# A change to a kernel

A Trainium2 kernel in raw Bass. Each change is traced through the code before it is run; then its result is given, and at the end why.

## The inputs

The reference program's inputs, by name, type and shape:

~~~text
x: float32 [16, 112, 256]
ctx_1024: float32 [16, 375, 256]
mask_Bx1xS2_ik1: int32 [16, 1, 375]
L0_xattn_Wq: float32 [256, 256]
L0_xattn_bq: float32 [256]
L0_xattn_Wk: float32 [256, 256]
L0_xattn_bk: float32 [256]
L0_xattn_Wv: float32 [256, 256]
L0_xattn_bv: float32 [256]
L0_xattn_Wo: float32 [256, 256]
L0_xattn_bo: float32 [256]
L0_xattn_g0: float32 [256]
L0_xattn_beta0: float32 [256]
L0_ffn_gate_w: float32 [256, 8]
L0_ffn_gate_b: float32 [8]
L0_ffn_rw1: float32 [8, 256, 512]
L0_ffn_rb1: float32 [8, 512]
L0_ffn_rw2: float32 [8, 256, 512]
L0_ffn_rb2: float32 [8, 512]
L0_ffn_rw3: float32 [8, 512, 256]
L0_ffn_rb3: float32 [8, 256]
L0_ffn_sw1: float32 [2, 256, 512]
L0_ffn_sb1: float32 [2, 512]
L0_ffn_sw2: float32 [2, 256, 512]
L0_ffn_sb2: float32 [2, 512]
L0_ffn_sw3: float32 [2, 512, 256]
L0_ffn_sb3: float32 [2, 256]
L1_xattn_Wq: float32 [256, 256]
L1_xattn_Wk: float32 [256, 256]
L1_xattn_Wv: float32 [256, 256]
L1_xattn_Wo: float32 [256, 256]
L1_ffn_W: float32 [256, 256]
L1_ffn_b: float32 [256]
L1_ffn_V_r: float32 [256, 32]
L1_ffn_C: float32 [256, 32]
~~~

## The kernel

This version passes the check below. Parts that the changes do not touch are left out, as marked.

~~~python
from contextlib import ExitStack
import concourse.bass as bass
from concourse import mybir
F32 = mybir.dt.float32
BF16 = mybir.dt.bfloat16
I32 = mybir.dt.int32
ALU = mybir.AluOpType
AX_X = mybir.AxisListType.X
ACT = mybir.ActivationFunctionType
P = 128
B, S, D = 16, 112, 256
K = 375
KC = 125
NKC = K // KC
KP = (NKC - 1) * KC + P
C = D // P
G = 4
NG = B // G
GS = G * S
E, SE, H = 8, 2, 512
HM = H // P
NH, HD = 16, 16
# ... lines 23 to 25 left out
DONE = tuple((2 * (i + 1) * GS + E * (P - 1)) // P for i in range(NG))
NTILE = DONE[-1]
SEG = NG * E
NV = 10
EPS = 1e-5
NEG = -1e9
class Count:
# ... lines 33 to 37 left out
    def now(self):
        return self.turn * self.per + (self.base + self.n)
# ... lines 40 to 43 left out
def first_layer(nc, ctx, stages, then, dram, x_res, xh_moe, weight1, weight2, slots, expert_row, row_base, weights, mhalf, ps, bank, ident, ones, tiles_ready, scattered, new_semaphore, pool_semaphore, block):
    def sb(name, shape, dt=F32):
        return ctx.enter_context(nc.sbuf_tensor(name, shape, dt))
    def sem(name):
        return new_semaphore(name)
    rw1, rw2, rw3 = weights
    (ctxT, ctxn, mask_i, drop, keep, sc, scm, probs, pT, uT, qT, xhT, xh), (wk1, wv1, cT, ka, kr, va), (sw1, sw2, sw3, gluT) = stages
    add = drop
# ... lines 52 to 69 left out
    stat = sb("stat", [S, G, 6])
    mv = sb("mv", [S, G, 2])
    rstd = sb("rstd", [S, G])
# ... lines 73 to 82 left out
    before = sb("before", [S, S])
    lower = sb("lower", [S, E, E])
    steps = sb("steps", [S, NT_E])
    tiles = sb("tiles", [S, NTILE])
    region = sb("region", [P, E])
    partition = sb("partition", [P, 1])
    zeros = sb("zeros", [P, D])
# ... lines 90 to 99 left out
    slot = gates
# ... lines 101 to 105 left out
    ntile = sb("ntile", [S, NG, E])
    prod = sb("prod", [S, NG, E, E])
# ... lines 108 to 114 stand in the diff
    row_of = sb("row_of", [S, NG, E])
    at_first = sb("at_first", [S, SEG + 1])
# ... lines 117 to 123 stand in the diff
    s = {n: sem(n) for n in (
        "qk_in", "fold_in", "ident_in", "x_in0", "x_in1", "x_in2", "x_in3", "small_in", "wk1_in", "wv1_in", "shared_in", "route_in",
# ... lines 126 to 136 left out
    U = SE * HM
# ... lines 138 to 142 left out
    def _(sp):
# ... lines 144 to 147 left out
        def load_context(i, j):
            b = i * G + j
            sp.dma_start(ctxT[:, j, :, :], dram["ctx_t"][b].rearrange("(c p) k -> p c k", p=P)).then_inc(s[f"ctx_in{j}"], 16)
            sp.dma_start(ctxn[:, j, :, :], dram["ctx"][b].rearrange("(c p) d -> p c d", p=KC)).then_inc(s[f"ctx_in{j}"], 16)
# ... lines 152 to 188 left out
        for dst, name in ((before, "before"), (iota, "iota"), (lower, "lower"), (steps, "steps"), (tiles, "tiles"), (region, "region"), (partition, "partition")):
# ... lines 190 to 221 left out
    def _(pool):
# ... lines 223 to 255 left out
        pool.memset(va[:], 1.0).then_inc(s["va_ready"], 1)
        pool.memset(zeros[:], 0.0).then_inc(s["zeros_ready"], 1)
        pool.wait_ge(s["small_in"], 16 * 6)
# ... lines 259 to 267 stand in the diff
        for i in range(NG):
            if i + 1 < NG:
# ... lines 270 to 272 left out
                for j in range(1, G):
                    mask((i + 1) * G + j)
# ... lines 275 to 290 stand in the diff
        second["gpsimd"](pool, n)
    @block.vector
    def _(v):
        V, done = nc.vector, s["dve"]
        n = Count()
        def mean_var(what, i, src):
            for j in range(G):
                V.bn_stats(stat[:, j, :], src(j)).then_inc(done, 1)
# ... lines 299 to 322 left out
        def scores(b):
            j = b % G
            v.wait_ge(s["s_ps"], b + 1)
            v.wait_ge(s["keep_ready"], b + 1)
            if b >= 2:
                v.wait_ge(s["p_ready"], b - 1)
            V.scalar_tensor_tensor(sc[:, b % 2, :], bank[4 + b % 2][0:S, 0:K], cq[:, j:j + 1], keep[:, j, :],
                                   ALU.add, ALU.mult).then_inc(s["s_read"], 1)
            v.wait_ge(s["s_read"], b + 1)
            V.tensor_tensor_reduce(out=scm[:, b % 2, :], in0=sc[:, b % 2, :], in1=add[:, j, :], scale=1.0,
                                   scalar=-3e38, op0=ALU.add, op1=ALU.max, accum_out=mx[:, j:j + 1]).then_inc(done, 1)
            v.wait_ge(done, n())
            V.tensor_scalar(nmx[:, j:j + 1], mx[:, j:j + 1], -1.0, None, ALU.mult).then_inc(s["max_ready"], 1)
# ... lines 336 to 357 left out
        def scaled(i, at):
# ... lines 359 to 363 left out
        def added(i, at):
# ... lines 365 to 373 left out
        def glu(i, m):
            v.wait_ge(s["silu_ready"], i * U + (m + 1))
            if i and m == 0:
                v.wait_ge(s["sh_ps"], i * G)
            V.scalar_tensor_tensor(gluT[:, m, :], bank[up_in(i, m)[1]][:, 0:GS], sb12[:, 1, m:m + 1], silu[:, m % 2, :],
                                   ALU.add, ALU.mult).then_inc(s["glu_ready"], 1)
# ... lines 380 to 460 left out
        def tiles_counted():
# ... lines 462 to 472 left out
            V.tensor_tensor(prod[:], lower[:].unsqueeze(1).to_broadcast([S, NG, E, E]),
                            ntile[:].unsqueeze(2).to_broadcast([S, NG, E, E]), ALU.mult).then_inc(done, 1)
            v.wait_ge(done, n())
            V.tensor_reduce(before_e[:], prod[:], axis=AX_X, op=ALU.add).then_inc(done, 1)
            v.wait_ge(done, n())
            V.tensor_tensor(first[:, 0:SEG].rearrange("p (g e) -> p g e", e=E), before_e[:],
                            before_g[:, 0:NG].unsqueeze(2).to_broadcast([S, NG, E]), ALU.add).then_inc(done, 1)
# ... lines 480 to 527 stand in the diff
            v.wait_ge(done, n())
            V.tensor_tensor(moves[:, k, :], moves[:, k, :], slot_f[:, k, :], ALU.add).then_inc(done, 1)
            v.wait_ge(done, n())
            V.tensor_copy(slots[:, k, :], moves[:, k, :]).then_inc(done, 1)
            n()
# ... lines 533 to 640 left out
        shared_out(i - 1, 3)
# ... lines 642 to 657 stand in the diff
        second["vector"](v, n)
    @block.scalar
    def _(a):
        A = nc.scalar.activation
# ... lines 662 to 696 left out
        def values(b):
# ... lines 698 to 768 left out
    def _(t):
        mm = nc.tensor.matmul
# ... lines 771 to 794 left out
        def scores(b):
            i, j = divmod(b, G)
            t.wait_ge(s[f"ctx_in{j}"], (i + 1) * 32)
            if b >= 2:
                t.wait_ge(s["s_read"], b - 1)
            for c in range(C):
                last = mm(bank[4 + b % 2][0:S, 0:K], qT[:, c, j * S:(j + 1) * S], ctxT[:, j, c, 0:K], start=c == 0, stop=c == C - 1)
            last.then_inc(s["s_ps"], 1)
# ... lines 803 to 866 left out
        def values(b):
# ... lines 868 to 993 left out
        t.wait_ge(s["v_ready"], NV)
# ... lines 995 to 998 left out
def routed_experts(nc, tensors, dram, expert_row, row_base, weights, ps, bank, ident, always, tiles_ready, scattered, new_semaphore, pool_semaphore):
# ... lines 1000 to 1006 stand in the diff
    s.update({n: pool_semaphore("c_" + n) for n in ("y_out0", "y_out1", "rb3_in0", "rb3_in1")})
    xg, yscr = dram["xg"], dram["yscr"]
    LAST = NTILE - 1
    def sync(sp):
        sp.wait_ge(tiles_ready, 2)
# ... lines 1012 to 1038 left out
    def vector(v, beside):
        V = nc.vector
        def front(n):
# ... lines 1042 to 1044 left out
            V.tensor_tensor(h1[:, q, :], bank[1 + 2 * q], rb12[:, q, 0:H], ALU.add).then_inc(s["h1_ready"], 1)
            v.wait_ge(s["p2_ps"], n + 1)
# ... lines 1047 to 1053 stand in the diff
                v.wait_ge(s[f"y_out{q}"], n // 2 * 16)
            v.wait_ge(s[f"rb3_in{q}"], (n // 2 + 1) * 16)
            v.wait_ge(s["y_ps"], n + 1)
            V.tensor_tensor(y[:, q, :], bank[6][:, 0:D], rb3[:, q, :], ALU.add).then_inc(s["y_ready"], 1)
# ... lines 1058 to 1063 left out
    def scalar(a, beside):
        A = nc.scalar.activation
        def rowsT_out(n):
            a.wait_ge(s["rT_ps"], n + 1)
            A(rowsT[:, n % 2, :], bank[0][:, 0:C * P], ACT.Copy).then_inc(s["rT_ready"], 1)
        def gT_out(n):
            a.wait_ge(s["gT_ps"], n + 1)
# ... lines 1071 to 1077 stand in the diff
        for n in range(LAST):
            if n + 2 < NTILE:
# ... lines 1080 to 1084 left out
    def tensor(t, beside):
        mm = nc.tensor.matmul
# ... lines 1087 to 1094 left out
        def up(n):
# ... lines 1096 to 1098 left out
            for k, (w, sign) in enumerate(((rw1, "p1_ps"), (rw2, "p2_ps"))):
                for c in range(C):
                    last = mm(bank[1 + 2 * q + k], rowsT[:, q, c * P:(c + 1) * P], w[:, e, c, :], start=c == 0, stop=c == C - 1)
                last.then_inc(s[sign], 1)
        def hidden_T(n):
# ... lines 1104 to 1110 stand in the diff
            e = t.value_load(expert_row[0:1, n:n + 1], min_val=0, max_val=E - 1)
            t.wait_ge(s["gT_ready"], n + 1)
            if n:
                t.wait_ge(s["y_ready"], n)
            for m in range(HM):
                last = mm(bank[6][:, 0:D], gT[:, q, m * P:(m + 1) * P], rw3[:, e, m, :], start=m == 0, stop=m == HM - 1)
            last.then_inc(s["y_ps"], 1)
# ... lines 1118 to 1132 left out
def second_layer(nc, tensors, first, routed, dram, out, x_res, weight1, weight2, slots, mhalf, ps, bank, ident, new_semaphore, pool_semaphore):
# ... lines 1134 to 1146 stand in the diff
    s.update({n: first[n] for n in ("mv_ready", "rstd_ready", "T_ps", "T_ready", "dve", "pool", "cT_in0", "cT_in1", "cT_in2", "wv1_in",
                                    "va_ready", "v_ps", "v_ready", "v_out0", "v_out1", "k_out0", "k_out1")})
# ... lines 1149 to 1152 left out
    TN = 2 * NG * C
    EARLY = NG - 1
# ... lines 1155 to 1168 left out
    def late_load(b):
        return B + b - NV
    def load_key_copies(eng, b, part):
        first_copy, n = ((0, 3), (3, 2), (5, 1))[part]
        eng.dma_start(kst[b % 4][first_copy * HD:(first_copy + n) * HD, :, :].rearrange("p h t -> p (h t)"),
                      kscr[b].rearrange("s (d g) x -> (s d) (g x)", d=HD)[0:n * HD, :]).then_inc(s[f"k_in{b % 4}"], 16)
# ... lines 1175 to 1182 stand in the diff
            eng.wait_ge(s["q_out"], i * 16)
        eng.tensor_copy(qa[:, 0, :, :], qr[:]).then_inc(s["q2_ready"], 1)
        eng.wait_ge(s["q2_ready"], 3 * i + 1)
        eng.tensor_tensor(qr[:], qr[:], qa[:, 0, :, :], ALU.subtract).then_inc(s["q2_ready"], 1)
    def split_rest(eng, i):
        eng.wait_ge(s["q2_ready"], 3 * i + 2)
# ... lines 1189 to 1226 stand in the diff
            if b + 1 < B:
                maxima(b + 1)
# ... lines 1229 to 1243 left out
    def gather(pool, i, j):
        b = i * G + j
        for q in range(2):
            pool.wait_ge(routed[f"y_out{q}"], (DONE[i] + 1 - q) // 2 * 16)
        if i:
            pool.wait_ge(s["mixed"], 2 * (b - G + 1))
        for k in range(2):
# ... lines 1251 to 1262 stand in the diff
                for k in range(2):
                    pool.wait_ge(s["scaled"], 2 * j + k + 1)
# ... lines 1265 to 1274 stand in the diff
            gather(pool, i, j)
        combine(i)
# ... lines 1277 to 1298 left out
    def combined(v, i, j):
        b = i * G + j
        v.wait_ge(s[f"y_in{j}"], (i + 1) * 32)
        for k, w in enumerate((weight1, weight2)):
            if k:
                v.wait_ge(s["mixed"], 2 * b + 1)
            v.scalar_tensor_tensor(x_res[:, b, :], yg[:, j, k, :], w[:, b:b + 1], x_res[:, b, :], ALU.mult, ALU.add).then_inc(s["mixed"], 1)
    def vector_beside(v, n, m):
        if m == 13:
            v.tensor_copy(identb[:], ident[:]).then_inc(s["identb_ready"], 1)
# ... lines 1309 to 1326 stand in the diff
            v.wait_ge(s["s_ps"], b * 8 + (g + 1))
            V.tensor_reduce(mxh[:, 2 * g:2 * g + 2], ps[0:S, 2 * (g % 2):2 * (g % 2) + 2, 0:K], axis=AX_X, op=ALU.max).then_inc(s["s_max"], 1)
        def negated_parts(b):
            base, slot = b * 4, b % 2
            v.wait_ge(s["s_max"], b * 8 + 8)
            if b >= 2:
                v.wait_ge(s["mT_ps"], b - 1)
            V.tensor_scalar(mparts[:, slot, 0, :], mxh[:], -1.0, None, ALU.mult).then_inc(s["m_ready"], 1)
            v.wait_ge(s["m_ready"], base + 1)
            V.scalar_tensor_tensor(mr[:, slot, :], mxh[:], -1.0, mparts[:, slot, 0, :], ALU.mult, ALU.subtract).then_inc(s["m_ready"], 1)
            v.wait_ge(s["m_ready"], base + 2)
            V.tensor_copy(mparts[:, slot, 1, :], mr[:, slot, :]).then_inc(s["m_ready"], 1)
            v.wait_ge(s["m_ready"], base + 3)
            V.tensor_tensor(mparts[:, slot, 2, :], mr[:, slot, :], mparts[:, slot, 1, :], ALU.subtract).then_inc(s["m_ready"], 1)
# ... lines 1341 to 1344 left out
            V.tensor_copy(mT[:, b % 2, :], ps[0:3 * NH, 0, 0:S // 2].bitcast(BF16)).then_inc(s["mT_ready"], 1)
# ... lines 1346 to 1356 left out
        def results(i):
            v.wait_ge(s["bf_added"], i + 1)
            for j in range(G):
# ... lines 1360 to 1362 left out
                V.tensor_tensor(res[:, j, :], o_of(j), x_res[:, i * G + j, :], ALU.add).then_inc(s["res_ready"], 1)
        for g in range(8):
            maximum(0, g)
        negated_parts(0)
        for g in range(2):
            maximum(1, g)
# ... lines 1369 to 1377 stand in the diff
            if ahead_of:
                maximum(b + 2, 0)
# ... lines 1380 to 1412 left out
    def query_out(a, i, m, at):
        a.wait_ge(s["q_ps"], i * C + (m + 1))
        if m == 0 and i:
            a.wait_ge(s["q3_ready"], i)
        nc.scalar.activation(qr[:, m, :], at[:, 0:GS], ACT.Copy, scale=0.25).then_inc(s["q1_ready"], 1)
    def chunk_out(a, what, i, c, at):
        a.wait_ge(s["T_ps"], TN + TURNS[what, i] * C + (c + 1))
        nc.scalar.activation(xhT[:, c, :], at[:, 0:GS], ACT.Copy).then_inc(s["T_ready"], 1)
    def store_queries(a, i):
        a.wait_ge(s["q3_ready"], i + 1)
        a.dma_start(qscr[i].rearrange("s p x -> p s x"), qa[:].rearrange("p s c t -> p s (c t)")).then_inc(s["q_out"], 16)
# ... lines 1424 to 1430 stand in the diff
            a.wait_ge(first["sh_read"], B)
            for q in range(2):
                a.wait_ge(s[f"k_out{q}"], B // 2 * 16)
                a.wait_ge(s[f"v_out{q}"], NV // 2 * 16)
        if 3 <= m < 6:
            dst, name = ((vrT, "vr_t"), (cfT, "cf_t"), (wf, "wf_t"))[m - 3]
            a.dma_start(dst[:], dram[name].rearrange("(c p) n -> p c n", p=P) if dst is wf else dram[name]).then_inc(s["weights_in"], 16)
        elif 6 <= m < 8:
            dst, name = ((wq1, "wq1_t"), (wo1, "wo1_t"))[m - 6]
# ... lines 1440 to 1475 stand in the diff
        def scaled(i, js):
            for j in js:
                b = i * G + j
                a.wait_ge(s[f"y_in{j}"], (i + 1) * 32)
                for k, w in enumerate((weight1, weight2)):
                    A(yg[:, j, k, :], yg[:, j, k, :], ACT.Copy, scale=w[:, b:b + 1]).then_inc(s["scaled"], 1)
        def exps(b, q):
            for k in range(NKC):
                a.wait_ge(s["st_ps"], (b * 4 + q) * NKC + (k + 1))
                A(pT[:, q % 2, k, :], bank[4 + k][0:KC, 0:QUAD * S], ACT.Exp).then_inc(s["p_ready"], 1)
        def keep_outputs(b):
# ... lines 1487 to 1515 stand in the diff
            exps(b, 1)
            if b in (G, 2 * G):
                load_queries(a, b // G + 1)
# ... lines 1519 to 1534 left out
    def chunk_over(t, src, c, at):
        for j in range(G):
            last = nc.tensor.transpose(at[:, j * S:(j + 1) * S], src[:, j, c * P:(c + 1) * P], ident[0:S, 0:S])
        last.then_inc(s["T_ps"], 1)
    def query_half(t, m, at):
        for c in range(C):
            last = nc.tensor.matmul(at[:, 0:GS], wq1[:, c, m * P:(m + 1) * P], xhT[:, c, :], start=c == 0, stop=c == C - 1)
        last.then_inc(s["q_ps"], 1)
    def tensor_beside(t, m, part):
        if m == 12 and part == 0:
            t.wait_ge(s["weights_in"], 16 * 6)
            for c in range(C):
# ... lines 1547 to 1553 stand in the diff
                        t.wait_ge(s["q1_ready"], i * C)
                    else:
                        t.wait_ge(s["wf_ready"], 1)
# ... lines 1557 to 1563 stand in the diff
                    t.wait_ge(s["q1_ready"], i * C + 1)
                query_half(t, part, bank[7])
    def tensor(t):
        mm = nc.tensor.matmul
        def late_values(b):
            m = late_load(b)
            lo, hi = late_banks(b)
            t.wait_ge(s[f"cT_in{m % 3}"], (m // 3 + 1) * 16)
            if b == NV:
# ... lines 1573 to 1583 stand in the diff
            for c in range(C):
                chunk_over(t, src, c, bank[c])
        def queries(i):
            t.wait_ge(s["T_ready"], TN + TURNS["q", i] * C + C)
            for m in range(C):
                query_half(t, m, bank[2 + m])
        def project(what, i, w, sign):
            t.wait_ge(s["T_ready"], TN + TURNS[what, i] * C + C)
            for j in range(G):
                for c in range(C):
                    last = mm(o_of(j), xhT[:, c, j * S:(j + 1) * S], w[:, c, :], start=c == 0, stop=c == C - 1)
                last.then_inc(s[sign], 1)
        def scores(b, g):
# ... lines 1597 to 1610 stand in the diff
            i, j = divmod(b, G)
            for k in range(NKC):
                if b or q:
# ... lines 1614 to 1626 stand in the diff
        def outputs_T(b):
            t.wait_ge(s["outT_ready"], b + 1)
# ... lines 1629 to 1645 stand in the diff
            scores(1, g)
        t.wait_ge(s["identb_ready"], 1)
# ... lines 1648 to 1657 stand in the diff
            what, i = blocks_in(b)
            ahead_of = b + 2 < B
            def score(g):
                if ahead_of:
# ... lines 1662 to 1668 stand in the diff
            score(0)
            score(1)
# ... lines 1671 to 1673 left out
            if b + 1 < B:
                t.wait_ge(s["s_max"], (b + 2) * 8 + 1 if ahead_of else (b + 2) * 8)
# ... lines 1676 to 1730 left out
def build_program(nc, dram, outs):
    with ExitStack() as ctx, ExitStack() as semaphores:
        def sb(name, shape, dt=F32):
            return ctx.enter_context(nc.sbuf_tensor(name, shape, dt))
# ... lines 1735 to 1739 left out
        bank = [ps[:, k, :] for k in range(8)]
        ident = sb("ident", [P, P])
# ... lines 1742 to 1747 left out
        expert_row = sb("expert_row", [1, NTILE], I32)
        row_base = sb("row_base", [1, NTILE], I32)
        always, tiles_ready, scattered = sem("always"), sem("tiles_ready"), sem("scattered")
        nc.sync.sem_inc(always, 1)
        dram = dict(dram)
        for name, shape, dt in (
                ("xg", [ROWS, D], F32), ("yscr", [NTILE * P, D], F32), ("kscr", [B, 3, P, C * KP], BF16),
                ("vscr", [B, KC, NKC * NH * (HD + 1)], F32), ("qscr", [NG, 3, P, C * GS], BF16)):
# ... lines 1756 to 1763 stand in the diff
        with ExitStack() as lent:
# ... lines 1765 to 1775 left out
        sw1, sw2, xh_moe, sw3, gluT = named(lent, (
            ("sw1", [P, SE, C, H], F32), ("sw2", [P, SE, C, H], F32), ("xh_moe", [S, B, D], F32), ("sw3", [P, SE, HM, D], F32),
# ... lines 1778 to 1791 stand in the diff
                                         ps, bank, ident, sem, sem)
        block = ctx.enter_context(nc.Block())
        first_layer(nc, lent, (attention, projected, (sw1, sw2, sw3, gluT)), then, dram, x_res, xh_moe, weight1, weight2,
                    slots, expert_row, row_base, weights, mhalf, ps, bank, ident, ones, tiles_ready, scattered, sem, sem, block)
def lay_out(inputs):
# ... lines 1797 to 1800 left out
    ctx_t = np.zeros((B, D, KP), np.float32)
# ... lines 1802 to 1807 left out
    out["wv1_t"], out["wo1_t"] = (t(a[x1 + n]) for n in ("Wv", "Wo"))
# ... lines 1809 to 1816 stand in the diff
    out["steps"] = np.tile(P * np.arange(NT_E, dtype=np.float32), (S, 1))
    out["region"] = np.tile(REGION * np.arange(E, dtype=np.float32), (P, 1))
    out["partition"] = np.arange(P, dtype=np.float32)[:, None]
    out["tiles"] = np.tile(np.arange(NTILE, dtype=np.float32), (S, 1))
# ... lines 1821 to 1834 left out
    dram = {name[3:]: nc.dram_tensor(name, a.shape, mybir.dt.from_np(a.dtype), kind="ExternalInput").ap()
            for name, a in arrays.items()}
# ... lines 1837 to 1840 left out
~~~

## The check

Each version is built for the chip and then run in the instruction-level simulator with its race detector on. The run must end, and the outputs must be finite and agree with the reference within bounds. A version can fail by a data race, a semaphore race, a deadlock, NaN or inf, wrong values, a read of memory that it has not written, or a refusal by the build. The simulator fills memory that was never written with NaN and refuses most reads of bytes that still belong to an earlier tile.

## Change 1, to the kernel above

~~~diff
--- before.py
+++ after.py
@@ -108,7 +108,7 @@
     before_e = sb("before_e", [S, NG, E])
     before_g = sb("before_g", [S, NG + 1])
     first = sb("first", [S, SEG + 1])
-    started = sb("started", [S, SEG, NTILE])
+    started = sb("started", [S, NTILE, SEG])
     begun = sb("begun", [S, NTILE])
     wraps = sb("wraps", [S, NTILE])
     expert_f = sb("expert_f", [S, NTILE])
@@ -117,7 +117,7 @@
     jump = sb("jump", [S, SEG])
     base_f = sb("base_f", [S, NTILE])
     shift = sb("shift", [S, NTILE])
-    behind, within = started[:, 0:B, :], started[:, B:2 * B, :]
+    behind, within = (started[:].rearrange("p t e -> p (t e)")[:, k * B * NTILE:(k + 1) * B * NTILE].rearrange("p (b t) -> p b t", b=B) for k in range(2))
     moves = sb("moves", [S, 2, B])
     pad_f = sb("pad_f", [P, E])
     pads = sb("pads", [P, E], I32)
@@ -259,9 +259,9 @@
         pool.tensor_tensor(sb3_b[:, 0, :], sb3_b[:, 0, :], sb3_b[:, 1, :], ALU.add).then_inc(s["sb3_ready"], 1)
         pool.wait_ge(s["sb3_ready"], 1)
         pool.tensor_scalar(sb3_b[:, 0, :], sb3_b[:, 0, :], 1.0 / SE, None, ALU.mult).then_inc(s["sb3_ready"], 1)
-        def scatter(i):
+        def scatter(i, batches=range(G)):
             pool.wait_ge(s["slots_ready"], i + 1)
-            for b in range(i * G, (i + 1) * G):
+            for b in (i * G + j for j in batches):
                 for k in range(2):
                     pool.indirect_dma_start(out=dram["xg"], out_offset=bass.IndirectOffsetOnAxis(ap=places[0:S, k, b:b + 1], axis=0),
                                             in_=xh_moe[:, b, :], in_offset=None).then_inc(scattered, 16)
@@ -275,16 +275,22 @@
                 if i:
                     power("x", i + 1)
             else:
-                scatter(i - 1)
+                scatter(i - 1, range(2))
             power("a", i)
+            if i + 1 == NG:
+                scatter(i - 1, range(2, G))
             power("h", i)
             add_bias(i)
             if 1 <= i < NG - 1:
                 scatter(i - 1)
-        scatter(NG - 1)
+        for j in range(G):
+            pool.wait_ge(s["p12_ps"], (NG - 1) * U + j + 1)
+            scatter(NG - 1, (j,))
         pool.wait_ge(s["zeros_ready"], 1)
         pool.wait_ge(s["pads_ready"], 1)
         for e in range(E):
+            if e % 2 == 0:
+                pool.wait_ge(s["p12_ps"], (NG - 1) * U + G + e // 2 + 1)
             pool.indirect_dma_start(out=dram["xg"], out_offset=bass.IndirectOffsetOnAxis(ap=pads[:, e:e + 1], axis=0),
                                     in_=zeros[:], in_offset=None).then_inc(scattered, 16)
         experts["gpsimd"](pool, lambda m: second["gpsimd_beside"](pool, n, m))
@@ -480,48 +486,51 @@
             V.tensor_copy(first[:, SEG:], before_g[:, NG:]).then_inc(done, 1)
             n()
             n()
+        def segments_begun():
+            v.wait_ge(done, n.now())
+            V.tensor_tensor(started[:], tiles[:].unsqueeze(2).to_broadcast([S, NTILE, SEG]),
+                            first[:, 1:].unsqueeze(1).to_broadcast([S, NTILE, SEG]), ALU.is_ge).then_inc(done, 1)
+            v.wait_ge(done, n())
+            V.tensor_reduce(begun[:], started[:], axis=AX_X, op=ALU.add).then_inc(done, 1)
+            n()
         def experts_of_tiles():
-            v.wait_ge(done, n.now())
-            V.tensor_tensor(started[:], tiles[:].unsqueeze(1).to_broadcast([S, SEG, NTILE]),
-                            first[:, 1:].unsqueeze(2).to_broadcast([S, SEG, NTILE]), ALU.is_ge).then_inc(done, 1)
-            v.wait_ge(done, n())
-            V.tensor_reduce(begun[:], started[:].rearrange("p e t -> p t e"), axis=AX_X, op=ALU.add).then_inc(done, 1)
-            V.tensor_reduce(wraps[:], started[:, E - 1::E, :].rearrange("p g t -> p t g"), axis=AX_X, op=ALU.add).then_inc(done, 1)
+            V.tensor_reduce(wraps[:], started[:, :, E - 1::E], axis=AX_X, op=ALU.add).then_inc(done, 1)
             n()
-            v.wait_ge(done, n())
-            V.scalar_tensor_tensor(expert_f[:], wraps[:], -float(E), begun[:], ALU.mult, ALU.add).then_inc(done, 1)
-            v.wait_ge(done, n())
-            V.tensor_copy(expert_row[:], expert_f[0:1, :]).then_inc(tiles_ready, 1)
-        def rows_of_segments():
             V.scalar_tensor_tensor(row_of[:], upto[:, 0:NG, :], float(P), region[0:S, :].unsqueeze(1).to_broadcast([S, NG, E]),
                                    ALU.mult, ALU.add).then_inc(done, 1)
             v.wait_ge(done, n())
+            V.scalar_tensor_tensor(expert_f[:], wraps[:], -float(E), begun[:], ALU.mult, ALU.add).then_inc(done, 1)
             V.scalar_tensor_tensor(at_first[:, 0:SEG], first[:, 0:SEG], -float(P), row_of[:].rearrange("p g e -> p (g e)"),
                                    ALU.mult, ALU.add).then_inc(done, 1)
             V.tensor_scalar(at_first[:, SEG:], first[:, SEG:], -float(P), float(E * REGION), ALU.mult, ALU.add).then_inc(done, 1)
-            n()
-            v.wait_ge(done, n())
+            n(2)
+            v.wait_ge(done, n())
+            V.tensor_copy(expert_row[:], expert_f[0:1, :]).then_inc(tiles_ready, 1)
             V.tensor_tensor(jump[:], at_first[:, 1:], at_first[:, 0:SEG], ALU.subtract).then_inc(done, 1)
             n()
         def rows_of_tiles():
             v.wait_ge(done, n.now())
-            V.tensor_tensor(started[:], started[:], jump[:].unsqueeze(2).to_broadcast([S, SEG, NTILE]), ALU.mult).then_inc(done, 1)
-            v.wait_ge(done, n())
-            V.tensor_reduce(base_f[:], started[:].rearrange("p e t -> p t e"), axis=AX_X, op=ALU.add).then_inc(done, 1)
-            v.wait_ge(done, n())
+            V.tensor_tensor(started[:], started[:], jump[:].unsqueeze(1).to_broadcast([S, NTILE, SEG]), ALU.mult).then_inc(done, 1)
+            v.wait_ge(done, n())
+            V.tensor_reduce(base_f[:], started[:], axis=AX_X, op=ALU.add).then_inc(done, 1)
+            n()
+        def moves_of_tiles():
+            v.wait_ge(done, n.now())
             V.scalar_tensor_tensor(base_f[:], tiles[:], float(P), base_f[:], ALU.mult, ALU.add).then_inc(done, 1)
             v.wait_ge(done, n())
             V.tensor_copy(row_base[:], base_f[0:1, :]).then_inc(tiles_ready, 1)
             V.scalar_tensor_tensor(shift[:], tiles[:], float(P), base_f[:], ALU.mult, ALU.subtract).then_inc(done, 1)
             n()
-        def slots_of_outputs(k):
+        def tiles_behind(k):
             v.wait_ge(done, n.now())
             V.tensor_tensor(behind, slot_f[:, k, :].unsqueeze(2).to_broadcast([S, B, NTILE]),
                             base_f[:].unsqueeze(1).to_broadcast([S, B, NTILE]), ALU.subtract).then_inc(done, 1)
             v.wait_ge(done, n())
             V.scalar_tensor_tensor(within, behind, float(P), shift[:].unsqueeze(1).to_broadcast([S, B, NTILE]),
                                    ALU.is_lt, ALU.mult).then_inc(done, 1)
-            v.wait_ge(done, n())
+            n()
+        def slots_of_outputs(k):
+            v.wait_ge(done, n.now())
             V.scalar_tensor_tensor(within, behind, 0.0, within, ALU.is_ge, ALU.mult).then_inc(done, 1)
             v.wait_ge(done, n())
             V.tensor_reduce(moves[:, k, :], within, axis=AX_X, op=ALU.add).then_inc(done, 1)
@@ -642,16 +651,22 @@
         rows_behind()
         tiles_counted()
         keys(15)
-        for m in range(U):
-            glu(i, m)
-            if m == 2:
-                experts_of_tiles()
-            elif m == 3:
-                rows_of_segments()
-            elif m == 4:
-                rows_of_tiles()
-            elif m in (5, 6):
-                slots_of_outputs(m - 5)
+        glu(i, 0)
+        segments_begun()
+        glu(i, 1)
+        experts_of_tiles()
+        glu(i, 2)
+        rows_of_tiles()
+        glu(i, 3)
+        moves_of_tiles()
+        tiles_behind(0)
+        glu(i, 4)
+        slots_of_outputs(0)
+        glu(i, 5)
+        tiles_behind(1)
+        glu(i, 6)
+        slots_of_outputs(1)
+        glu(i, 7)
         for j in range(G):
             shared_out(i, j)
         experts["vector"](v, lambda m: second["vector_beside"](v, n, m))
@@ -1000,7 +1015,7 @@
     def sem(name):
         return new_semaphore(name)
     rw1, rw2, rw3 = weights
-    h1, h2, act1, glu, rows, rowsT, rb12, rb3, y, gT = tensors
+    h1, h2, rows, rowsT, rb12, rb3, y, gT = tensors
     s = {n: sem("c_" + n) for n in (
         "rows_in0", "rows_in1", "rT_ps", "rT_ready", "p1_ps", "p2_ps", "h1_ready", "silu_ready", "h2_ready",
         "glu_ready", "gT_ps", "gT_ready", "y_ps", "y_ready", "bias_in0", "bias_in1")}
@@ -1047,7 +1062,7 @@
             V.tensor_tensor(h2[:, q, :], bank[2 + 2 * q], rb12[:, q, H:2 * H], ALU.add).then_inc(s["h2_ready"], 1)
             v.wait_ge(s["silu_ready"], n + 1)
             v.wait_ge(s["h2_ready"], n + 1)
-            V.tensor_tensor(glu[:, q, :], act1[:, q, :], h2[:, q, :], ALU.mult).then_inc(s["glu_ready"], 1)
+            V.tensor_tensor(h2[:, q, :], h1[:, q, :], h2[:, q, :], ALU.mult).then_inc(s["glu_ready"], 1)
         def back(n):
             q = n % 2
             if n >= 2:
@@ -1071,7 +1086,7 @@
             A(gT[:, n % 2, :], bank[5], ACT.Copy).then_inc(s["gT_ready"], 1)
         def silu(n):
             a.wait_ge(s["h1_ready"], n + 1)
-            A(act1[:, n % 2, :], h1[:, n % 2, :], ACT.Silu).then_inc(s["silu_ready"], 1)
+            A(h1[:, n % 2, :], h1[:, n % 2, :], ACT.Silu).then_inc(s["silu_ready"], 1)
         rowsT_out(0)
         rowsT_out(1)
         silu(0)
@@ -1104,7 +1119,7 @@
             q = n % 2
             t.wait_ge(s["glu_ready"], n + 1)
             for m in range(HM):
-                last = nc.tensor.transpose(bank[5][:, m * P:(m + 1) * P], glu[:, q, m * P:(m + 1) * P], ident[:])
+                last = nc.tensor.transpose(bank[5][:, m * P:(m + 1) * P], h2[:, q, m * P:(m + 1) * P], ident[:])
             last.then_inc(s["gT_ps"], 1)
         def down(n):
             q = n % 2
@@ -1134,13 +1149,13 @@
     DEPTH = 3 * 2 * HD
     QUAD = 4
     yscr, kscr, vscr, qscr = (dram[n] for n in ("yscr", "kscr", "vscr", "qscr"))
-    ((wv1, cT, qst, vt, va, kst_2, kst_3, pT, outT, heads, res, mxh, mr, mparts, mT, rec),
-     (wq1, wo1, wf, vrT, cfT, bf_b, identb, stat, mv, rstd, yg, xh, xhT, qa, qr, kst_0, kst_1)) = tensors
-    kst = (kst_0, kst_1, kst_2, kst_3)
+    ((cT_1, cT_2, kst_1, vt, qst_1, kst_2, kst_3, va, pT, outT, heads, res, mxh, mr, mparts, mT, rec),
+     (wq1, wo1, wf, vrT, cfT, bf_b, identb, stat, mv, rstd, yg, xh, xhT, qa, qr, kst_0, qst_0, wv1, cT_0)) = tensors
+    kst, qst, cT = (kst_0, kst_1, kst_2, kst_3), (qst_0, qst_1), (cT_1, cT_0, cT_2)
     s = {n: new_semaphore("d_" + n) for n in (
-        "weights_in", "wf_ps", "wf_ready", "identb_ready", "below_in", "scaled", "added", "mixed", "xh_ready",
+        "weights_in", "wf_ps", "wf_ready", "identb_ready", "below_ready", "scaled", "added", "mixed", "xh_ready",
         "q_ps", "q1_ready", "q2_ready", "q3_ready", "q_out", "qs_in0", "qs_in1",
-        "k_in0", "k_in1", "k_in2", "k_in3", "v_in0", "v_in1", "s_ps", "s_max", "m_ready", "mT_ps", "mT_ready", "clear",
+        "k_in0", "k_in1", "k_in2", "k_in3", "v_in0", "v_in1", "s_ps", "s_max", "m_ready", "mT_ps", "mT_ready", "clear", "ones_ready",
         "mrow_in0", "mrow_in1", "st_ps", "p_ready", "pv_ps", "outT_ready", "out_ps", "heads_ready", "o_ps", "x3_ready", "bf_added",
         "f_ps", "res_ready", "res_out0", "res_out1", "res_out2", "res_out3")}
     s.update({n: pool_semaphore("d_" + n) for n in ("y_in0", "y_in1", "y_in2", "y_in3")})
@@ -1175,8 +1190,15 @@
     def load_keys(eng, b):
         for part in range(3):
             load_key_copies(eng, b, part)
-    def load_ones(eng, b):
-        eng.dma_start(kst[b][DEPTH:P, :, :].rearrange("p h t -> p (h t)").bitcast(F32), dram["one_rows"]).then_inc(s[f"k_in{b}"], 16)
+    def load_context(eng, b):
+        m = late_load(b)
+        eng.dma_start(cT[m % 3][:], dram["ctx_t"][b].rearrange("(c p) k -> p c k", p=P)).then_inc(s[f"cT_in{m % 3}"], 16)
+    def ones_below(pool, b):
+        pool.memset(kst[b][DEPTH:P, :, :].rearrange("p h t -> p (h t)"), 1.0).then_inc(s["ones_ready"], 1)
+        pool.wait_ge(s["ones_ready"], b + 1)
+    def zeros_below(pool, slot):
+        pool.memset(qst[slot][DEPTH:P, :, :].rearrange("p h t -> p (h t)"), 0.0).then_inc(s["below_ready"], 1)
+        pool.wait_ge(s["below_ready"], slot + 1)
     def split_queries(eng, i):
         eng.wait_ge(s["q1_ready"], (i + 1) * C)
         if i:
@@ -1189,38 +1211,31 @@
         eng.tensor_copy(qa[:, 1, :, :], qr[:]).then_inc(s["q2_ready"], 1)
         eng.wait_ge(s["q2_ready"], 3 * i + 3)
         eng.tensor_tensor(qa[:, 2, :, :], qr[:], qa[:, 1, :, :], ALU.subtract).then_inc(s["q3_ready"], 1)
+        eng.wait_ge(s["q3_ready"], i + 1)
     def since(m):
         return [(i, m - DONE[i]) for i in range(EARLY)]
     def sync(sp):
-        def load_context(b):
-            m = late_load(b)
-            sp.dma_start(cT[:, m % 3, :, :], dram["ctx_t"][b].rearrange("(c p) k -> p c k", p=P)).then_inc(s[f"cT_in{m % 3}"], 16)
         def load_values(b):
             sp.dma_start(vt[:, b % 2, :, :, :].rearrange("p c h d -> p (c h d)"), vscr[b]).then_inc(s[f"v_in{b % 2}"], 16)
-        def no_rows(slot):
-            sp.dma_start(qst[DEPTH:P, slot, :, :].rearrange("p h t -> p (h t)").bitcast(F32), dram["no_rows"]).then_inc(s["below_in"], 16)
         def maxima(b):
             i, j = divmod(b, G)
             sp.wait_ge(s["mT_ready"], b + 1)
-            sp.wait_ge(s["below_in"], 2 * 16)
+            sp.wait_ge(s["below_ready"], min(i, 1) + 1)
             for k in range(3):
-                sp.dma_start(qst[DEPTH + k:DEPTH + k + 1, i % 2, :, j * S:(j + 1) * S], mT[k * NH:(k + 1) * NH, b % 2, :]).then_inc(s[f"mrow_in{b % 2}"], 16)
+                sp.dma_start(qst[i % 2][DEPTH + k:DEPTH + k + 1, :, j * S:(j + 1) * S], mT[k * NH:(k + 1) * NH, b % 2, :]).then_inc(s[f"mrow_in{b % 2}"], 16)
         def results(i):
             for j in range(G):
                 sp.wait_ge(s["res_ready"], i * G + (j + 1))
                 sp.dma_start(out[i * G + j], res[:, j, :]).then_inc(s[f"res_out{j}"], 16)
         sp.wait_ge(routed["p2_ps"], NTILE)
-        sp.dma_start(wv1[:], dram["wv1_t"].rearrange("(c p) n -> p c n", p=P)).then_inc(s["wv1_in"], 16)
-        load_context(NV)
-        load_context(NV + 1)
-        no_rows(0)
-        load_context(NV + 2)
+        load_keys(sp, 1)
+        load_context(sp, NV + 1)
+        load_context(sp, NV + 2)
         load_values(0)
-        no_rows(1)
-        load_values(1)
         for b in range(NV, NV + 3):
             sp.wait_ge(s["v_ps"], b + 1)
-            load_context(b + 3)
+            load_context(sp, b + 3)
+        load_values(1)
         maxima(0)
         for b in range(B):
             i, j = divmod(b, G)
@@ -1251,12 +1266,20 @@
             pool.indirect_dma_start(out=yg[:, j, k, :], out_offset=None, in_=yscr[0:DONE[i] * P, :],
                                     in_offset=bass.IndirectOffsetOnAxis(ap=slots[0:S, k, b:b + 1], axis=0)).then_inc(s[f"y_in{j}"], 16)
     def gpsimd_beside(pool, n, m):
+        if m == 4:
+            ones_below(pool, 0)
+        elif m == 6:
+            zeros_below(pool, 0)
         for i, t in since(m):
             if 1 <= t <= 2:
                 for j in range(2 * (t - 1), 2 * t):
                     gather(pool, i, j)
-            elif t == 3:
+            elif t == 5:
                 rstd_of(pool, n, NORMS["q", i])
+            elif t == 10 and i + 1 < EARLY:
+                split_queries(pool, i)
+            elif t == 11 and i + 1 < EARLY:
+                split_rest(pool, i)
     def gpsimd(pool, n):
         def combine(i):
             for j in range(G):
@@ -1265,10 +1288,14 @@
                     if k:
                         pool.wait_ge(s["added"], 2 * j + k)
                     pool.tensor_tensor(x_res[:, i * G + j, :], x_res[:, i * G + j, :], yg[:, j, k, :], ALU.add).then_inc(s["added"], 1)
-        pool.wait_ge(routed["y_ready"], NTILE)
-        pool.memset(va[:, :, :, :, HD:HD + 1], 1.0).then_inc(s["va_ready"], 1)
+        ones_below(pool, 1)
+        ones_below(pool, 2)
         split_queries(pool, EARLY - 1)
         split_rest(pool, EARLY - 1)
+        ones_below(pool, 3)
+        zeros_below(pool, 1)
+        pool.memset(va[:, :, :, :, HD:HD + 1], 1.0).then_inc(s["va_ready"], 1)
+        pool.wait_ge(s["va_ready"], 2)
         i = NG - 1
         for j in range(G):
             pool.wait_ge(s["p_ready"], (2 * j + 2) * NKC)
@@ -1309,18 +1336,14 @@
             v.wait_ge(s["wf_ps"], 1)
             v.tensor_tensor(wf[:], wf[:], bank[7].rearrange("p (c n) -> p c n", c=C), ALU.add).then_inc(s["wf_ready"], 1)
         for i, t in since(m):
-            if 2 <= t <= 3:
-                for j in range(2 * (t - 2), 2 * (t - 1)):
+            if 3 <= t <= 4:
+                for j in range(2 * (t - 3), 2 * (t - 2)):
                     combined(v, i, j)
-            if t == 3:
+            elif t == 5:
                 v.wait_ge(s["mixed"], (i + 1) * 2 * G)
                 mean_var(v, n, i)
-            elif t == 4:
+            elif t == 6:
                 normalized(v, i, NORMS["q", i])
-            elif t == 7 and i + 1 < EARLY:
-                split_queries(v, i)
-            elif t == 8 and i + 1 < EARLY:
-                split_rest(v, i)
     def vector(v, n):
         V, done = nc.vector, s["dve"]
         def maximum(b, g):
@@ -1369,9 +1392,9 @@
         turned(0)
         for g in range(2, 8):
             maximum(1, g)
+        negated_parts(1)
         v.wait_ge(s["v_ready"], B)
         V.memset(bank[7][:], 0.0).then_inc(s["clear"], 1)
-        negated_parts(1)
         for b in range(B):
             what, i = blocks_in(b)
             ahead_of = b + 2 < B
@@ -1424,7 +1447,7 @@
     def load_queries(a, i):
         a.wait_ge(s["q_out"], (i + 1) * 16)
         for r, k in enumerate((0, 0, 0, 1, 1, 2)):
-            a.dma_start(qst[r * HD:(r + 1) * HD, i % 2, :, :].rearrange("p h t -> p (h t)"),
+            a.dma_start(qst[i % 2][r * HD:(r + 1) * HD, :, :].rearrange("p h t -> p (h t)"),
                         qscr[i, k].rearrange("(d g) x -> d (g x)", d=HD)).then_inc(s[f"qs_in{i % 2}"], 16)
     def scalar_beside(a, m):
         if m == 3:
@@ -1440,36 +1463,30 @@
             a.dma_start(dst[:], dram[name].rearrange("(c p) n -> p c n", p=P)).then_inc(s["weights_in"], 16)
         elif m == 8:
             a.dma_start(bf_b[:], dram["bf"].rearrange("(o n) -> o n", o=1).to_broadcast([S, D])).then_inc(s["weights_in"], 16)
-        elif 9 <= m < 17:
-            b, part = divmod(m - 9, 4)
-            if part < 3:
-                load_key_copies(a, b, part)
-            else:
-                load_ones(a, b)
+        elif 9 <= m < 12:
+            load_key_copies(a, 0, m - 9)
+        elif m == 12:
+            a.dma_start(wv1[:], dram["wv1_t"].rearrange("(c p) n -> p c n", p=P)).then_inc(s["wv1_in"], 16)
+        elif m == 13:
+            load_context(a, NV)
         for i, t in since(m):
-            if t == 5:
+            if t == 7:
                 for c in range(C):
                     chunk_out(a, "q", i, c, bank[7])
-            elif t == 6:
+            elif t == 8:
                 for h in range(C):
                     query_out(a, i, h, bank[7])
-            elif t == 9:
+            elif t == 12:
                 store_queries(a, i)
-        if m == NTILE - 1:
-            a.wait_ge(routed["p2_ps"], NTILE)
-            load_queries(a, 0)
+            elif t == 14 and i == 0:
+                load_queries(a, 0)
     def scalar(a):
         A = nc.scalar.activation
         def late_values(b):
             lo, hi = late_banks(b)
-            if b == NV:
-                a.wait_ge(s["va_ready"], 2)
             a.wait_ge(s["v_ps"], b + 1)
             A(va[:, b - NV, 0:2, :, 0:HD], bank[lo][0:KC, :].rearrange("p (c h d) -> p c h d", c=2, d=HD), ACT.Copy)
             A(va[:, b - NV, 2, :, 0:HD], bank[hi][0:KC, 0:D].rearrange("p (h d) -> p h d", d=HD), ACT.Copy).then_inc(s["v_ready"], 1)
-        def store_values(b):
-            a.wait_ge(s["v_ready"], b + 1)
-            a.dma_start(vscr[b], va[:, b - NV, :, :, :].rearrange("p c h d -> p (c h d)")).then_inc(s[f"v_out{b % 2}"], 16)
         def turned_over(what, i):
             for c in range(C):
                 chunk_out(a, what, i, c, bank[c])
@@ -1487,29 +1504,27 @@
             a.wait_ge(s["pv_ps"], b + 1)
             A(outT[:].rearrange("p q t -> p (q t)"), bank[7][:, 0:GS], ACT.Copy).then_inc(s["outT_ready"], 1)
         def load_values(b):
-            if b >= NV:
-                a.wait_ge(s[f"v_out{b % 2}"], B // 2 * 16)
             a.dma_start(vt[:, b % 2, :, :, :].rearrange("p c h d -> p (c h d)"), vscr[b]).then_inc(s[f"v_in{b % 2}"], 16)
+        for c in range(C):
+            chunk_out(a, "q", EARLY - 1, c, bank[7 - c])
         late_values(NV)
+        load_keys(a, 2)
+        for m in range(C):
+            query_out(a, EARLY - 1, m, bank[7 - m])
         late_values(NV + 1)
-        a.wait_ge(routed["y_ps"], NTILE)
-        load_keys(a, 2)
-        load_ones(a, 2)
-        for b in range(NV, NV + 2):
-            store_values(b)
+        late_values(NV + 2)
         load_queries(a, 1)
-        for b in range(NV + 2, B):
-            late_values(b)
-            store_values(b)
+        late_values(NV + 3)
+        late_values(NV + 4)
         load_keys(a, 3)
-        load_ones(a, 3)
+        late_values(NV + 5)
         store_queries(a, EARLY - 1)
         for b in range(B):
             what, i = blocks_in(b)
             exps(b, 0)
             if b:
                 keep_outputs(b - 1)
-                if b + 1 < B:
+                if b + 1 < NV:
                     load_values(b + 1)
             if b == G + 1:
                 store_queries(a, NG - 1)
@@ -1547,7 +1562,7 @@
                 last = nc.tensor.matmul(bank[7][:, c * D:(c + 1) * D], vrT[:, c * P:(c + 1) * P], cfT[:], start=True, stop=True)
             last.then_inc(s["wf_ps"], 1)
         for i, tt in since(m):
-            if tt == 5:
+            if tt == 7:
                 if part == 0:
                     t.wait_ge(s["xh_ready"], (NORMS["q", i] + 1) * G)
                     if i:
@@ -1557,7 +1572,7 @@
                 else:
                     t.wait_ge(s["T_ready"], TN + TURNS["q", i] * C + 1)
                 chunk_over(t, xh, part, bank[7])
-            elif tt == 6:
+            elif tt == 8:
                 if part == 0:
                     t.wait_ge(s["T_ready"], TN + TURNS["q", i] * C + C)
                 else:
@@ -1573,11 +1588,10 @@
                 t.wait_ge(s["wv1_in"], 2 * 16)
             t.wait_ge(s["v_ready"], b - 1)
             if b == NV + 1:
-                t.wait_ge(routed["y_ready"], NTILE)
                 t.wait_ge(s["q1_ready"], EARLY * C)
             for k in range(NKC):
                 for c in range(C):
-                    last = mm(bank[lo if k < 2 else hi][0:KC, (k % 2) * D:(k % 2 + 1) * D], cT[:, m % 3, c, k * KC:(k + 1) * KC],
+                    last = mm(bank[lo if k < 2 else hi][0:KC, (k % 2) * D:(k % 2 + 1) * D], cT[m % 3][:, c, k * KC:(k + 1) * KC],
                               wv1[:, c, :], start=c == 0, stop=c == C - 1)
             last.then_inc(s["v_ps"], 1)
         def turn_over(src):
@@ -1597,14 +1611,14 @@
             i, j = divmod(b, G)
             for k in range(2):
                 h = 2 * g + k
-                last = mm(bank[2 * (g % 2) + k][0:S, 0:K], qst[0:DEPTH, i % 2, h, j * S:(j + 1) * S], kst[b % 4][0:DEPTH, h, 0:K], start=True, stop=True)
+                last = mm(bank[2 * (g % 2) + k][0:S, 0:K], qst[i % 2][0:DEPTH, h, j * S:(j + 1) * S], kst[b % 4][0:DEPTH, h, 0:K], start=True, stop=True)
             last.then_inc(s["s_ps"], 1)
         def maxima_T(b):
             t.wait_ge(s["m_ready"], b * 4 + 4)
             nc.tensor.transpose(ps[0:3 * NH, 0, 0:S // 2].bitcast(BF16), mparts[:, b % 2, :, :].rearrange("p s h -> p (s h)"),
                                 identb[0:S, 0:S]).then_inc(s["mT_ps"], 1)
         def arrived(b):
-            t.wait_ge(s[f"k_in{b % 4}"], (b // 4 + 1) * 3 * 16 + 16)
+            t.wait_ge(s[f"k_in{b % 4}"], (b // 4 + 1) * 3 * 16)
             semaphore, value = queries_in(b)
             t.wait_ge(semaphore, value)
         def transposed(b, q):
@@ -1614,13 +1628,14 @@
                     t.wait_ge(s["p_ready"], (b * 4 + (q - 1)) * NKC + (k + 1))
                 for h in range(QUAD):
                     last = mm(bank[4 + k][:, h * S:(h + 1) * S], kst[b % 4][:, QUAD * q + h, k * KC:k * KC + P],
-                              qst[:, i % 2, QUAD * q + h, j * S:(j + 1) * S], start=True, stop=True)
+                              qst[i % 2][:, QUAD * q + h, j * S:(j + 1) * S], start=True, stop=True)
                 last.then_inc(s["st_ps"], 1)
         def outputs(b, q):
             t.wait_ge(s["p_ready"], (b * 4 + q) * NKC + NKC)
             for k in range(NKC):
                 for h in range(QUAD):
-                    last = mm(bank[7][32 * h:32 * h + HD + 1, q * S:(q + 1) * S], vt[:, b % 2, k, QUAD * q + h, :],
+                    values = vt[:, b % 2] if b < NV else va[:, b - NV]
+                    last = mm(bank[7][32 * h:32 * h + HD + 1, q * S:(q + 1) * S], values[:, k, QUAD * q + h, :],
                               pT[:, q % 2, k, h * S:(h + 1) * S], start=k == 0, stop=k == NKC - 1)
             if q == 3:
                 last.then_inc(s["pv_ps"], 1)
@@ -1629,17 +1644,28 @@
             for q in range(QUAD):
                 last = nc.tensor.transpose(bank[2][0:S, q * P:(q + 1) * P], outT[:, q, :], ident[:])
             last.then_inc(s["out_ps"], 1)
-        late_values(NV)
-        late_values(NV + 1)
         arrived(0)
         scores(0, 0)
         scores(0, 1)
-        for g in range(2, 8):
-            if g % 2 == 0:
-                late_values(NV + 1 + g // 2)
+        t.wait_ge(s["xh_ready"], EARLY * G)
+        t.wait_ge(routed["y_ready"], NTILE)
+        for c in range(C):
+            chunk_over(t, xh, c, bank[7 - c])
+        late_values(NV)
+        for g in range(2, 4):
             t.wait_ge(s["s_max"], g - 1)
             scores(0, g)
-        late_values(B - 1)
+        t.wait_ge(s["T_ready"], TN + EARLY * C)
+        for m in range(C):
+            query_half(t, m, bank[7 - m])
+        for g in range(4, 6):
+            t.wait_ge(s["s_max"], g - 1)
+            scores(0, g)
+        late_values(NV + 1)
+        for g in range(6, 8):
+            t.wait_ge(s["s_max"], g - 1)
+            scores(0, g)
+        late_values(NV + 2)
         arrived(1)
         for g in range(2):
             t.wait_ge(s["s_max"], 8 + g - 1)
@@ -1648,10 +1674,11 @@
         t.wait_ge(s["s_max"], 8 + 1)
         maxima_T(0)
         t.wait_ge(s["mT_ready"], 1)
-        scores(1, 2)
-        for g in range(3, 8):
+        for g in range(2, 8):
             t.wait_ge(s["s_max"], 8 + g - 1)
             scores(1, g)
+            if g % 2:
+                late_values(NV + 2 + g // 2)
         t.wait_ge(s["v_ready"], B)
         t.wait_ge(s["clear"], 1)
         for b in range(B):
@@ -1662,7 +1689,12 @@
                     t.wait_ge(s["s_max"], (b + 2) * 8 + (g - 1))
                     scores(b + 2, g)
             t.wait_ge(s[f"mrow_in{b % 2}"], (b // 2 + 1) * 48)
-            t.wait_ge(s[f"v_in{b % 2}"], (b // 2 + 1) * 16)
+            if b < 4:
+                t.wait_ge(s["ones_ready"], b + 1)
+            if b < NV:
+                t.wait_ge(s[f"v_in{b % 2}"], (b // 2 + 1) * 16)
+            elif b == NV:
+                t.wait_ge(s["va_ready"], 2)
             transposed(b, 0)
             if ahead_of:
                 arrived(b + 2)
@@ -1756,8 +1788,9 @@
             dram[name] = nc.dram_tensor(name, shape, dt, kind="Internal").ap()
         with ExitStack() as lent:
             own = named(lent, (
-                ("d_wv1", [P, C, D], F32), ("d_cT", [P, 3, C, KP], F32), ("qst", [P, 2, NH, GS], BF16), ("vt", [KC, 2, NKC, NH, HD + 1], F32),
-                ("d_va", [KC, B - NV, NKC, NH, HD + 1], F32), ("kst_2", [P, NH, KP], BF16), ("kst_3", [P, NH, KP], BF16),
+                ("cT_1", [P, C, KP], F32), ("cT_2", [P, C, KP], F32), ("kst_1", [P, NH, KP], BF16), ("vt", [KC, 2, NKC, NH, HD + 1], F32),
+                ("qst_1", [P, NH, GS], BF16), ("kst_2", [P, NH, KP], BF16), ("kst_3", [P, NH, KP], BF16),
+                ("d_va", [KC, B - NV, NKC, NH, HD + 1], F32),
                 ("d_pT", [KC, 2, NKC, GS], F32), ("outT", [P, 4, S], F32),
                 ("heads", [S, B, D], F32), ("res", [S, G, D], F32), ("mxh", [S, NH], F32), ("mr", [S, 2, NH], F32),
                 ("mparts", [S, 2, 3, NH], BF16), ("mT", [3 * NH, 2, S], BF16), ("rec", [S, NH], F32)))
@@ -1778,14 +1811,15 @@
             ("gluT", [P, SE * HM, GS], F32)))
         def then(first):
             of_experts = named(ctx, (
-                ("h1", [P, 2, H], F32), ("h2", [P, 2, H], F32), ("act1", [P, 2, H], F32), ("glu", [P, 2, H], F32),
+                ("h1", [P, 2, H], F32), ("h2", [P, 2, H], F32),
                 ("rows", [P, 2, D], F32), ("rowsT", [P, 2, C * P], F32), ("rb12", [P, 2, 2 * H], F32), ("rb3", [P, 2, D], F32),
                 ("y", [P, 2, D], F32), ("gT", [P, 2, H], F32)))
             ahead = named(ctx, (
                 ("wq1", [P, C, D], F32), ("wo1", [P, C, D], F32), ("wf", [P, C, D], F32), ("vrT", [32, D], F32), ("cfT", [32, D], F32),
                 ("bf_b", [S, D], F32), ("identb", [P, P], BF16), ("d_stat", [S, G, 6], F32), ("d_mv", [S, G, 2], F32),
                 ("d_rstd", [S, G], F32), ("yg", [S, G, 2, D], F32), ("d_xh", [S, G, D], F32), ("d_xhT", [P, C, GS], F32),
-                ("qa", [P, 3, C, GS], BF16), ("qr", [P, C, GS], F32), ("kst_0", [P, NH, KP], BF16), ("kst_1", [P, NH, KP], BF16)))
+                ("qa", [P, 3, C, GS], BF16), ("qr", [P, C, GS], F32), ("kst_0", [P, NH, KP], BF16),
+                ("qst_0", [P, NH, GS], BF16), ("d_wv1", [P, C, D], F32), ("cT_0", [P, C, KP], F32)))
             experts, routed = routed_experts(nc, of_experts, dram, expert_row, row_base, weights, ps, bank, ident, always,
                                              tiles_ready, scattered, sem, sem)
             return experts, second_layer(nc, (own, ahead), first, routed, dram, outs["out"], x_res, weight1, weight2, slots, mhalf,
@@ -1809,8 +1843,6 @@
     by_feature = np.arange(D).reshape(NH // C, C, HD).transpose(1, 2, 0).reshape(-1)
     out["wk1_t"], out["wq1_t"] = (t(a[x1 + n][by_feature]) for n in ("Wk", "Wq"))
     out["wf_t"], out["vr_t"], out["cf_t"], out["bf"] = t(a[f1 + "W"]), t(a[f1 + "V_r"]), t(a[f1 + "C"]), a[f1 + "b"]
-    out["one_rows"] = np.full((P - 3 * 2 * HD, NH * KP // 2), 0x3F803F80, np.uint32).view(np.float32)
-    out["no_rows"] = np.zeros((P - 3 * 2 * HD, NH * GS // 2), np.float32)
     out["before"] = np.triu(np.ones((S, S), np.float32), 1)
     out["iota"] = np.tile(np.arange(E, dtype=np.float32), (S, 1))
     out["lower"] = np.tile(np.tril(np.ones((E, E), np.float32), -1), (S, 1, 1))
~~~

### Trace

1. Hunks in order.
- `started` becomes [S, NTILE, SEG]; `behind` and `within` become flat views of it.
- `scatter` takes batches. The last scatters and the pad scatters gain waits on `p12_ps`.
- The routing arithmetic is cut into smaller functions placed between `glu(i, m)` calls.
- The experts drop `act1` and `glu`; `h1` and `h2` are overwritten in place.
- `qst` and `cT` become separate tensors, some in `own`, some in `ahead`, and `kst_1` moves from `ahead` to `own`. Pool memsets replace the DMAs of ones and zeros.
- Beside work shifts in tile index, and early splits go to Pool.
- Late values stay in `va` instead of passing through `vscr`. The late order on PE, ACT and SP changes.
- The waits on `k_in`, `v_in`, `ones_ready`, `va_ready`, `below_ready` change.

2. Sizes of the views. NG=4, E=8, SEG=32. DONE is (896(i+1)+1016)//128 = 14, 21, 28, 35, so NTILE=35. `started` holds 35*32=1120 elements, and two views of 16*35=560 fill it exactly. `E - 1::E` on the last axis picks 7, 15, 23, 31, the four wraps, so the result is [S, 35].

3. Do the `done` counts still match? `segments_begun` makes two increments and calls `n()` twice. `experts_of_tiles` does `wraps`, `row_of`, then waits for both. Then come `expert_f` and two `at_first` writes: three increments against `n(2)` plus `n()`. Next is `jump` with one `n()`. `expert_row` increments `tiles_ready`, not `done`. Count's call line is left out, so whether it takes an argument is unseen.

4. Could a routing operand be read early? `rows_of_tiles` waits `n.now()` for `jump`; `moves_of_tiles` waits for `base_f`. `tiles_behind(0)` waits for `shift` before overwriting `started`, whose last reader, the `base_f` reduce, was waited for already. `tiles_behind(1)` waits `n.now()` covering the last copy of `slots_of_outputs(0)`. All closed.

5. Scatter coverage. i=0 and 1 scatter inside i=1 and 2. At i=3, batches 8, 9 go first and 10, 11 after `power("a", 3)`; then 12 to 15. Every batch goes once. U=8, so the new waits run 25 to 28 and 29 to 32 = NG*U. If `p12_ps` rises once per m, as `silu_ready` does in `glu`, 32 is reached. Its increment is left out. The printed `glu` waits on nothing from these scatters, so no cycle shows.

6. In-place experts. `silu(n)` waits `h1_ready` n+1 and the product waits `silu_ready` n+1. The next `h1[:, q]` write is Vector's own, in `front(n+2)` after `p1_ps` n+3. `h2[:, q]` is read by PE in `hidden_T(n)` and rewritten in `front(n+2)` after `p2_ps` n+3. Is the transpose finished then? The old code had the same need for `glu[:, q]`, but after two more waits, `silu_ready` and `h2_ready`. The calling loops are left out. If `front(n+2)` follows `back(n)`, its wait `y_ps` n+1 implies `gT` of n and hence the transposes. PE matmuls complete in program order, as the Trainium skill's TensorE page states. No printed line contradicts that, though this remains a dependence on hidden order.

7. Space. `ahead` with the expert tensors changes by -8192 -12096 +14336 +2048 +3024 = -880 bytes. `own` up to `va`: cT 6048, kst_1 18144, vt 24672, qst_1 39008, kst_2 51104, kst_3 63200, va 82784; before it was 90096. Both shrink.

8. Are expert weights overwritten too soon? rw1 and rw2 are 32768 bytes each and rw3 the same. If `own` starts over them, SP's opening loads after `p2_ps` NTILE write only the first 24672 bytes, within rw1. ACT writes kst_2, qst_1, kst_3, va after `v_ps` NV+1, which PE issues after `wait_ge(routed["y_ready"], NTILE)`. Good.

9. Pool lost `wait_ge(routed["y_ready"], NTILE)` and starts with `ones_below(pool, 1)` and `(pool, 2)`. What orders them? `y_out0` and `rb3_in0` are Pool semaphores, so Pool evidently stores y, and storing tile 34 needs `y_ready` 35. That loop is left out. The later kst_3, qst_1 and `va` memsets follow `split_queries(2)`, which needs `q1_ready` 6, produced after PE's `y_ready` wait.

10. `ones_below(pool, 0)` at m=4 and `zeros_below(pool, 0)` at m=6 touch `ahead` memory. ACT waits `sh_read`, `k_out`, `v_out` at m=3. A `y_ready` 5 passes through ACT's `gT_out(4)`, after that point. Pool's exact position is unseen; m=4 fits the chain.

11. SP reads kscr[1] with no `k_out` wait in `second_layer`'s `sync`. `p2_ps` 35 requires `rT_ready` 35 from ACT, issued after ACT's m=3 waits. Ordered. `arrived` now wants 48 per buffer use, three copies, with the ones counted on `ones_ready` (b+1 for b<4, issued 0, 1, 2, 3). Zeros reach 1 for slot 0 and 2 for slot 1, and `maxima` waits `min(i, 1) + 1` before writing rows 96 to 98. No byte of rows 96 to 127 stays unwritten.

12. Context slots: b=10 is m=16, slot 1, `cT_0`, loaded by ACT at m=13; count 6*16 after five earlier loads. b=11 takes slot 2, b=12 slot 0 with 7*16. b=13 reuses slot 1 after `v_ps` 11. `wv1_in` reaches 32. Correct.

13. Beside times. i=0: mean 19, norm 20, chunks 21, query 22, split 24 and 25, store 26, load 28. i=1: chunks 28, query 29 (needs `q3_ready` 1, given at 25), split 31 and 32, store 33. i=2: mean 33, norm 34. ACT used m=34 before; whether Vector also calls it is left out, and PE's `xh_ready` 12 depends on it.

14. PSUM for block 2. Chunks go to banks 7 and 6 after `y_ready` 35, which covers bank 6's read and, through ACT order, `query_out(1)` on bank 7. Queries rewrite them after `T_ready` TN+6. `late_values(11)` waits `q1_ready` 6. The removed wait at NV+1 suggests NV uses banks 4 and 5; `y_ready` covers those too. `scores(0, 0)` and `(0, 1)` use banks 0 to 3, whose readers precede `glu_ready` 35, waited in `hidden_T(34)`. Vector clears bank 7 only after `v_ready` 16.

15. Late cycle? PE 10, 11, 12, then 13, 14, 15 at g=3, 5, 7; ACT evacuates in that order. Between, ACT waits `q_out` 32, from m=33's store, and `q3_ready` 3 only after value 15. `negated_parts(1)` needs `s_max` 16, which PE reaches without it. `load_values(1)` after `v_ps` 13 is free of them. No cycle.

16. Values. `vt` serves b<10: SP loads 0 and 1, ACT loads 2 to 9 after `pv_ps` of the slot's last reader. For b>=10, `va` columns 0 to 15 come under `v_ready` 16 and column 16 under `va_ready` 2. ACT and Pool write disjoint columns, so dropping ACT's `va_ready` wait is harmless.

17. Weighing. No fault follows from printed lines. The riskiest new access is Pool's ones into `kst_1` and `kst_2` without the old wait, closed by Pool's own y stores if they stand where the semaphores imply; next is `h2` in place. The forecast is a pass, with doubt left for hidden loop order.

Verdict before the run: it passes the check (chance of passing: 75 in 100).

### Result

The version passed the check. It also gave the right result on a Trainium2 chip.

## Why change 1 passed

A near version read memory that it had not written, or went out of bounds:

~~~text
RuntimeError: Attempt to read data for sbuf tensor rw1 (id: 52) accessed memory that's potentially conflicting with
  - cT_1 (line 1769, 
~~~

From that version to this one:

~~~diff
--- before.py
+++ after.py
@@ -1152,5 +1152,5 @@
     ((cT_1, cT_2, kst_1, vt, qst_1, kst_2, kst_3, va, pT, outT, heads, res, mxh, mr, mparts, mT, rec),
      (wq1, wo1, wf, vrT, cfT, bf_b, identb, stat, mv, rstd, yg, xh, xhT, qa, qr, kst_0, qst_0, wv1, cT_0)) = tensors
-    kst, qst, cT = (kst_0, kst_1, kst_2, kst_3), (qst_0, qst_1), (cT_0, cT_1, cT_2)
+    kst, qst, cT = (kst_0, kst_1, kst_2, kst_3), (qst_0, qst_1), (cT_1, cT_0, cT_2)
     s = {n: new_semaphore("d_" + n) for n in (
         "weights_in", "wf_ps", "wf_ready", "identb_ready", "below_ready", "scaled", "added", "mixed", "xh_ready",
@@ -1212,4 +1212,5 @@
         eng.wait_ge(s["q2_ready"], 3 * i + 3)
         eng.tensor_tensor(qa[:, 2, :, :], qr[:], qa[:, 1, :, :], ALU.subtract).then_inc(s["q3_ready"], 1)
+        eng.wait_ge(s["q3_ready"], i + 1)
     def since(m):
         return [(i, m - DONE[i]) for i in range(EARLY)]
~~~

The easiest place to break is the early context load. ACT now issues `load_context(a, NV)` at `m == 13`, while the routed experts still have tiles to run and PE still reads `rw1` in `up(n)`. For b=10, `late_load` gives 16, and 16 % 3 = 1, so the load writes `cT[1]`.

In this version `cT` is `(cT_1, cT_0, cT_2)`, so slot 1 is `cT_0`. That tensor is allocated in `ahead` from `ctx`, beside the expert tensors. `cT_1` and `cT_2` stand first in `own`, allocated from `lent`. Their first writers are SP's loads of NV+2 (m=18, slot 0) and NV+1 (m=17, slot 2), both after `sp.wait_ge(routed["p2_ps"], NTILE)`. PE's up matmuls have then finished with `rw1`.

The near version had `(cT_0, cT_1, cT_2)`. The same ACT load then wrote `cT_1` at tile 13, and its message names a read of `rw1` in conflict with `cT_1`. That fits the differing tuple exactly; the `rw1` allocation itself is left out, so the message supplies the overlap. The rule comes from the code: an early-loaded slot must lie outside memory shared with live expert weights.

The other differing line, `eng.wait_ge(s["q3_ready"], i + 1)`, is not tied to this message; what its absence alone would do is not run.

The trace in hindsight. The forecast was right, but the deciding place was only half seen. Step 12 states "b=10 is m=16, slot 1, `cT_0`, loaded by ACT at m=13" and closes on semaphore counts; it never asks which memory each slot occupies. Step 8 puts `own` over `rw1`, but covers only writers after the experts' waits. Step 17 ranks Pool's ones and `h2` above this load. 

Steps 3, 5, 6, 9, 10, 13 and 14 leaned on left-out lines: Count's call, the `p12_ps` increment, expert loop order, Pool's y stores, Vector's call at m=34, and `late_banks`. The pass shows that these held in the run, without showing the lines.

To carry over. When a load is moved ahead of a phase boundary and its buffers are split between separate and shared memory, compute the slot index of each early load and check that the tuple maps it to the tensor outside the memory still being read.
